# A change to a kernel

A Trainium2 kernel in Tile. Each change is traced through the code before it is run; then its result is given, and at the end why.

## The inputs

From the reference program:

~~~python
kernel_name = 'mk_xattn_ffn_d1_seqx_r2_6991c6'
~~~

The reference program's inputs, by name, type and shape:

~~~text
x: float32 [4, 1024, 512]
ctx_1024: float32 [4, 1024, 512]
L0_xattn_Wq: float32 [512, 512]
L0_xattn_bq: float32 [512]
L0_xattn_Wk: float32 [512, 512]
L0_xattn_bk: float32 [512]
L0_xattn_Wv: float32 [512, 512]
L0_xattn_bv: float32 [512]
L0_xattn_Wo: float32 [512, 512]
L0_xattn_bo: float32 [512]
L0_ffn_clip_x: float32 [1]
L0_ffn_clip_down: float32 [1]
L0_ffn_w_gate: float32 [1408, 512]
L0_ffn_w_up: float32 [1408, 512]
L0_ffn_w_down: float32 [512, 1408]
~~~

## The kernel

This version passes the check below. Parts that the changes do not touch are left out, as marked.

~~~python
# ... lines 1 to 4 stand in the diff
from concourse import bass_isa, mybir
from concourse.masks import make_identity
# ... lines 7 to 12 stand in the diff
PSUM = bass.MemoryType.PSUM
DRAM = bass.MemoryType.DRAM
P = 128
B, N, C = 4, 1024, 512
NH, D = 16, 32
FF = 1408
NCC = C // P
NIC = FF // P
QB = 256
NQB = N // QB
TEXT = NQB - 1
NT = B * N // P
TB = 512
NTB = B * N // TB
GROUPS = [(i, min(i + 4, NIC)) for i in range(0, NIC, 4)]
RESIDENT = 4
QK_SCALE = 1.0 / math.sqrt(D)
NEG = -1.0e30
EPS = 1e-5
QMAX = 127.0
MAGIC = 1.5 * 2.0**23
@with_exitstack
def kernel_body(ctx: ExitStack, tc: tile.TileContext, x, kv, Wq, bq, Wk, bk, Wv, bv, Wo, bo, clip_x, clip_down, w_gate, w_up, w_down, out):
    nc = tc.nc
    x_tok = x.rearrange("b n c -> (b n) c")
    kv_tok = kv.rearrange("b n c -> (b n) c")
    out_tok = out.rearrange("b n c -> (b n) c")
    cpool = ctx.enter_context(tc.tile_pool(name="cpool", bufs=1))
    small = ctx.enter_context(tc.tile_pool(name="small", bufs=3))
    dram = ctx.enter_context(tc.tile_pool(name="dram", bufs=1, space=DRAM))
    x1_d = dram.tile([B * N, C], F32, tag="x1_d", name="x1_d")
    h_d = [dram.tile([P, NIC, TB], F32, tag=f"h_d{i}", name=f"h_d{i}") for i in range(NTB - RESIDENT)]
    nc.scalar.preload_act_table_set("natural_log_exp_and_others")
    ident = cpool.tile([P, P], F32, tag="ident", name="ident")
    make_identity(nc, ident)
    identb = cpool.tile([P, P], BF16, tag="identb", name="identb")
    nc.vector.tensor_copy(identb, ident)
    ones = cpool.tile([P, P], F32, tag="ones", name="ones")
    nc.gpsimd.memset(ones, 1.0)
    magic_neg = cpool.tile([P, 1], F32, tag="magic_neg", name="magic_neg")
    nc.gpsimd.memset(magic_neg, -MAGIC)
    sig = {}
    for name, clip in (("x", clip_x), ("h", clip_down)):
        c = cpool.tile([P, 1], F32, tag=f"sig_{name}", name=f"sig_{name}")
        nc.scalar.dma_start(c, clip.partition_broadcast(P))
        nc.scalar.activation(c, c, AF.Exp, scale=-1.0)
        nc.vector.tensor_scalar_add(c, c, 1.0)
        nc.vector.reciprocal(c, c)
        sig[name] = c
    mv2 = cpool.tile([P, NT, 2], F32, tag="mv2", name="mv2")
    mx2 = cpool.tile([P, NT], F32, tag="mx2", name="mx2")
    mn2 = cpool.tile([P, NT], F32, tag="mn2", name="mn2")
    wgT = cpool.tile([P, NCC, FF], BF16, tag="wgT", name="wgT")
# ... lines 66 to 71 stand in the diff
        t = small.tile([P, n], F32, tag=f"rs_t{n}", name=f"t_{name}")
        r = small.tile([P, n], F32, tag=f"rs_r{n}", name=f"r_{name}")
        nc.vector.tensor_scalar_add(v, var, EPS)
        nc.scalar.activation(s, v, AF.Ln)
        nc.scalar.activation(s, s, AF.Exp, scale=-0.5)
        nc.vector.tensor_mul(t, s, s)
        nc.vector.tensor_mul(t, t, v)
        nc.vector.tensor_scalar(t, t, -0.5, 1.5, ALU.mult, ALU.add)
        nc.vector.tensor_mul(r, t, s)
        return r
    def quantise_rows(w, q, scale, n, name):
        rcp = small.tile([P, 1], F32, tag="q_rcp", name=f"rcp_{name}")
        nc.vector.tensor_reduce(scale, w, AX.X, ALU.max, apply_absolute_value=True)
        nc.vector.tensor_scalar_mul(scale, scale, 1.0 / QMAX)
        nc.vector.reciprocal(rcp, scale)
        nc.vector.tensor_scalar(w, w, rcp, -QMAX - 1.0, ALU.mult, ALU.max)
        nc.vector.tensor_scalar(w, w, QMAX, MAGIC, ALU.min, ALU.add)
        nc.vector.tensor_scalar_add(q, w, -MAGIC)
    def tensor_scale(amax_p, name):
        amax = small.tile([P, 1], F32, tag="ts_amax", name=f"amax_{name}")
        nc.gpsimd.partition_all_reduce(amax, amax_p, P, bass_isa.ReduceOp.max)
        scale = cpool.tile([P, 1], F32, tag=f"scale_{name}", name=f"scale_{name}")
        rcp = cpool.tile([P, 1], F32, tag=f"rcp_{name}", name=f"rcp_{name}")
        nc.vector.tensor_mul(scale, sig[name], amax)
        nc.vector.tensor_scalar_mul(scale, scale, 1.0 / QMAX)
        nc.vector.reciprocal(rcp, scale)
        return scale, rcp
    with ExitStack() as actx:
        ap = actx.enter_context(tc.tile_pool(name="ap", bufs=1))
        qp = actx.enter_context(tc.tile_pool(name="qp", bufs=4))
# ... lines 102 to 108 stand in the diff
        def load_block(src, c, tag, bufs=1):
            t = ld.tile([P, 2, C], F32, tag=tag, name=f"{tag}_{c}", bufs=bufs)
            nc.sync.dma_start(t, src[c * QB : (c + 1) * QB, :].rearrange("(t p) c -> p t c", p=P))
            return t
        W = {name: ap.tile([P, NCC, C], F32, tag=name, name=f"{name}_sb") for name in ("Wk", "Wv", "Wq", "Wo")}
        onesb = ap.tile([P, P], BF16, tag="onesb", name="onesb")
        nc.vector.memset(onesb, 1.0)
        idle = ps_mm.tile([P, 512], F32, tag="mm", name="idle")
        rhs = onesb.unsqueeze(1).to_broadcast([P, 4, P])
        for _ in range(24):
            nc.tensor.matmul(idle.rearrange("p (a b) -> p a b", a=4), onesb, rhs, start=True, stop=True)
        cb0 = load_block(kv_tok, 0, "cb")
        for name, w in (("Wk", Wk), ("Wv", Wv)):
            for ci in range(NCC):
                nc.sync.dma_start(W[name][:, ci, :], w[ci * P : (ci + 1) * P, :])
        xb0 = load_block(x_tok, 0, "xb")
        for name, w in (("Wq", Wq), ("Wo", Wo)):
            nc.sync.dma_start(W[name], w.rearrange("(c p) f -> p c f", p=P))
        brow = ap.tile([3 * NCC, P], F32, tag="brow", name="brow")
        for i, bias in enumerate((bq, bk, bv)):
            nc.scalar.dma_start(brow[i * NCC : (i + 1) * NCC, :], bias.rearrange("(c p) -> c p", p=P))
        bo_b = ap.tile([P, C], F32, tag="bo_b", name="bo_b")
        nc.scalar.dma_start(bo_b, bo.partition_broadcast(P))
        bqk = ap.tile([P, 3 * NCC], F32, tag="bqk", name="bqk")
        def columns_of_biases():
            pb = ps_mm.tile([P, 512], F32, tag="mm", name="pb")
            nc.tensor.matmul(pb[:, : 3 * NCC], brow, ident[: 3 * NCC, : 3 * NCC], start=True, stop=True)
            nc.vector.tensor_scalar_mul(bqk[:, :NCC], pb[:, :NCC], QK_SCALE)
            nc.vector.tensor_copy(bqk[:, NCC:], pb[:, NCC : 3 * NCC])
        def output_bias():
            bvr = wk2.tile([P, NCC, P], F32, tag="wst", name="bvr", bufs=1)
            nc.vector.tensor_copy(bvr, bqk[:, 2 * NCC :].unsqueeze(2).to_broadcast([P, NCC, P]))
            pb = ps_mm.tile([P, 512], F32, tag="mm", name="pbo")
            for cc in range(NCC):
                nc.tensor.matmul(pb, bvr[:, cc, :], W["Wo"][:, cc, :], start=(cc == 0), stop=(cc == NCC - 1))
            nc.vector.tensor_tensor(bo_b, pb, bo_b, ALU.add)
# ... lines 145 to 147 left out
        NMB = 4
# ... lines 149 to 151 left out
        Q, K, V = {}, {}, {}
        cbs, xbs = {0: cb0}, {0: xb0}
        def transposed(src, c, what):
            t = wk2.tile([P, NCC, QB], F32, tag="tT", name=f"{what}T_{c}", bufs=1)
            for i in range(2):
                pt = ps_mm.tile([P, NCC, P], F32, tag="mm", name=f"pt_{what}_{c}_{i}")
                for cc in range(NCC):
                    nc.tensor.transpose(pt[:, cc, :], src[:, i, cc * P : (cc + 1) * P], ident)
                nc.scalar.copy(t[:, :, i * P : (i + 1) * P], pt)
                yield t
        def project_rows(dst, w, b, rhs, scale, c):
            for co in range(0, NCC, 2):
                pk = ps_mm.tile([P, 2, QB], F32, tag="mm", name=f"pp_{c}_{co}")
                for a in range(2):
                    for ci in range(NCC):
                        lhs = W[w][:, ci, (co + a) * P : (co + a + 1) * P]
                        nc.tensor.matmul(pk[:, a, :], lhs, rhs[:, ci, :], start=(ci == 0), stop=(ci == NCC - 1))
                for a in range(2):
# ... lines 170 to 216 stand in the diff
        class Block:
            def __init__(self, b, qb):
                self.b, self.qb, self.c = b, qb, b * NQB + qb
                self.text = qb == TEXT
                self.keys = [b * NQB + k for k in range(NQB)] if self.text else [self.c]
                self.n = f"{b}_{qb}"
            def begin(self):
                self.oT = wk2.tile([P, NCC, QB], F32, tag="oT", name=f"oT_{self.n}", bufs=OUTS)
        class Unit:
            def __init__(self, block, g, part, parts):
                self.k, self.g, self.part, self.parts = block, g, part, parts
                self.n = f"{block.n}_{g}_{part}"
        state = {}
        def pair(name):
            return ps_sc.tile([P, 2, 2, QB], F32, tag="sc", name=name)
        def maxima(u):
            k, g = u.k, u.g
            q = Q[k.c]
            if u.part == 0:
                state[k.n, g] = small.tile([P, 2, 2, 2, 2], F32, tag="nmh", name=f"nmh_{u.n}", bufs=4)
            nmh = state[k.n, g]
            prs = [pair(f"s_{u.n}_{h}") for h in range(2)]
            if not k.text:
                for i in range(2):
                    for j in range(4):
                        nc.tensor.matmul(
                            prs[j // 2][:, j % 2, i, :], q[rows_of(j), g, i * P : (i + 1) * P], K[k.c][rows_of(j), g, :], start=True, stop=True
                        )
                for h in range(2):
                    nc.vector.tensor_reduce(nmh[:, h, :, :, 0], prs[h], AX.X, ALU.max, negate=True)
            else:
                i, half = u.part // 2, u.part % 2
                n = 2 * QB - (P if half and i == 0 else 0)
                for kk in range(2):
                    w = min(QB, n - kk * QB)
                    for j in range(4):
                        nc.tensor.matmul(
                            prs[j // 2][:, j % 2, kk, :w],
                            q[rows_of(j), g, i * P : (i + 1) * P],
                            K[k.keys[2 * half + kk]][rows_of(j), g, :w],
                            start=True,
                            stop=True,
                        )
                for h in range(2):
                    s = prs[h].rearrange("p j k q -> p j (k q)")
                    if half:
# ... lines 263 to 269 stand in the diff
                nm = small.tile([P, 4, 2], F32, tag="nm", name=f"nm_{u.n}")
                nc.vector.tensor_tensor(nm, nmh[:, :, :, 0], nmh[:, :, :, 1], ALU.min)
            else:
                nm = nmh[:, :, :, 0]
            nm = nm.rearrange("p j i -> p i j")
            nm2 = nm2s[turn[0] % NMB]
# ... lines 276 to 288 stand in the diff
            q = Q[k.c]
            prs = [pair(f"t_{u.n}_{h}") for h in range(2)]
            for j in range(4):
                rhs = nmT[j * D : j * D + 2, :].unsqueeze(1).to_broadcast([2, 2, QB])
                nc.tensor.matmul(prs[j // 2][:, j % 2, :, :], onesb[j * D : j * D + 2, :], rhs, start=True, stop=False)
            diag = k.text and u.part == TEXT
            for n in range(2):
                cols = slice(P, QB) if diag and n else slice(0, QB)
                for j in range(4):
                    nc.tensor.matmul(
                        prs[j // 2][:, j % 2, n, cols], kc[rows_of(j), g, n * P : (n + 1) * P], q[rows_of(j), g, cols], start=False, stop=(n == 1)
                    )
# ... lines 301 to 306 stand in the diff
                    nc.gpsimd.affine_select(out=d, in_=d, compare_op=ALU.is_ge, fill=0.0, base=0, pattern=[[0, 4], [1, P]], channel_multiplier=-1)
            u.pT = pT
            if u.part == 0:
                state["sum", k.n, g] = wk2.tile([P, 4, QB], F32, tag="sp", name=f"sp_{u.n}")
            sp = state["sum", k.n, g]
            for n in range(2):
                cols = slice(P, QB) if diag and n else slice(0, QB)
                if u.part == 0 and n == 0:
                    continue
                a = pT[:, :, 0, :] if u.part == 0 else sp[:, :, cols]
                nc.gpsimd.tensor_tensor(sp[:, :, cols], a, pT[:, :, n, cols], ALU.add)
        def values(u):
            k, g = u.k, u.g
            if u.part == 0:
                state["av"] = ps_av.tile([P, 2, QB], F32, tag="av", name=f"av_{u.n}")
            av = state["av"]
            diag = k.text and u.part == TEXT
            last = u.part == u.parts - 1
            va = V[k.keys[u.part]]
            for n in range(2):
                cols = slice(P, QB) if diag and n else slice(0, QB)
                for j in range(4):
                    nc.tensor.matmul(
                        av[rows_of(j), 0, cols],
                        va[:, n, g * P + j * D : g * P + (j + 1) * D],
                        u.pT[:, j, n, cols],
                        start=(u.part == 0 and n == 0),
                        stop=(last and n == 1),
                        tile_position=(0, j * D),
                        skip_group_check=True,
                    )
            if last:
                sp = state.pop(("sum", k.n, g))
                for j in range(4):
                    nc.tensor.matmul(
                        av[rows_of(j), 1, :], ones[:, :D], sp[:, j, :], start=False, stop=True, tile_position=(0, j * D), skip_group_check=True
                    )
# ... lines 344 to 493 stand in the diff
    hp = ctx.enter_context(tc.tile_pool(name="hp", bufs=RESIDENT))
    ps_g = ctx.enter_context(tc.tile_pool(name="ps_g", bufs=2, space=PSUM))
    ps_u = ctx.enter_context(tc.tile_pool(name="ps_u", bufs=2, space=PSUM))
    ps_t = ctx.enter_context(tc.tile_pool(name="ps_t", bufs=2, space=PSUM))
    ps_o = ctx.enter_context(tc.tile_pool(name="ps_o", bufs=2, space=PSUM))
    NTT = TB // P
    mean = fp.tile([P, NT], F32, tag="mean", name="mean")
    nc.vector.tensor_copy(mean, mv2[:, :, 0])
    rstd = rstd_of(mv2[:, :, 1], NT, "ln2")
    nc.vector.tensor_sub(mx2, mx2, mean)
    nc.vector.tensor_sub(mn2, mean, mn2)
    nc.vector.tensor_max(mx2, mx2, mn2)
    nc.vector.tensor_mul(mx2, mx2, rstd)
    amax_x = small.tile([P, 1], F32, tag="amax_p", name="amax_x")
    nc.vector.tensor_reduce(amax_x, mx2, AX.X, ALU.max)
# ... lines 509 to 513 left out
    def load_x1(tb, tag):
        t = f2.tile([P, NTT, C], F32, tag=tag, name=f"{tag}_{tb}")
        nc.sync.dma_start(t, x1_d[tb * TB : (tb + 1) * TB, :].rearrange("(t p) c -> p t c", p=P))
        return t
    def quantised_x(tb):
        xt = load_x1(tb, "xt")
        for t in range(NTT):
            n = tb * NTT + t
            nc.vector.tensor_scalar(xt[:, t, :], xt[:, t, :], mean[:, n : n + 1], ax[:, n : n + 1], ALU.subtract, ALU.mult)
        nc.vector.tensor_scalar(xt, xt, -QMAX - 1.0, QMAX, ALU.max, ALU.min)
        q = f2.tile([P, NTT, C], BF16, tag="xq", name=f"xq_{tb}")
        nc.vector.tensor_scalar(q, xt, MAGIC, -MAGIC, ALU.add, ALU.add)
        qT = f2.tile([P, NCC, TB], BF16, tag="xqT", name=f"xqT_{tb}")
        for cc in range(NCC):
            pt = ps_t.tile([P, TB], BF16, tag="tr", name=f"ptx_{tb}_{cc}")
            for t in range(NTT):
                nc.tensor.transpose(pt[:, t * P : (t + 1) * P], q[:, t, cc * P : (cc + 1) * P], identb)
            nc.scalar.copy(qT[:, cc, :], pt)
        return qT
    wdT = fp.tile([P, NIC, C], BF16, tag="wdT", name="wdT")
    sd = fp.tile([P, NCC], F32, tag="sd", name="sd")
    def down_unit(hc):
# ... lines 536 to 538 left out
        quantise_rows(w, q, sd[:, hc : hc + 1], FF, f"d_{hc}")
        for i0, i1 in GROUPS:
            n = i1 - i0
            pt = ps_t.tile([P, 4, P], BF16, tag="tr", name=f"ptd_{hc}_{i0}")
            for i in range(n):
                nc.tensor.transpose(pt[:, i, :], q[:, (i0 + i) * P : (i0 + i + 1) * P], identb)
            nc.scalar.copy(wdT[:, i0:i1, hc * P : (hc + 1) * P], pt[:, :n, :])
# ... lines 546 to 548 left out
    for tb in range(NTB):
        qT = nxt
        h = hp.tile([P, NIC, TB], F32, tag="h", name=f"h_{tb}")
        for ic in range(NIC):
            pg = ps_g.tile([P, TB], F32, tag="pg", name=f"pg_{tb}_{ic}")
            pu = ps_u.tile([P, TB], F32, tag="pu", name=f"pu_{tb}_{ic}")
            for ps, w in ((pg, wgT), (pu, wuT)):
                for cc in range(NCC):
                    nc.tensor.matmul(ps, w[:, cc, ic * P : (ic + 1) * P], qT[:, cc, :], start=(cc == 0), stop=(cc == NCC - 1))
            s = f3.tile([P, TB], F32, tag="silu", name=f"silu_{tb}_{ic}")
            nc.scalar.activation(s, pg, AF.Silu, scale=sg[:, ic : ic + 1])
            nc.vector.scalar_tensor_tensor(h[:, ic, :], pu, su[:, ic : ic + 1], s, ALU.mult, ALU.mult)
            for n, (i0, i1) in enumerate(GROUPS):
                if ic == i1 - 1:
                    col = tb * len(GROUPS) + n
                    nc.vector.tensor_reduce(hmax[:, col : col + 1], h[:, i0:i1, :], AX.XY, ALU.max, apply_absolute_value=True)
            if ic == NIC // 2 and tb + 1 < NTB:
# ... lines 566 to 572 left out
    amax_h = small.tile([P, 1], F32, tag="amax_p", name="amax_h")
    nc.vector.tensor_reduce(amax_h, hmax, AX.X, ALU.max)
    scale_h, rcp_h = tensor_scale(amax_h, "h")
    srow = fp.tile([P, C], F32, tag="srow", name="srow")
    psr = ps_o.tile([P, C], F32, tag="po", name="psr")
# ... lines 578 to 582 left out
    for tb in list(range(len(h_d), NTB)) + list(range(len(h_d))):
# ... lines 584 to 588 left out
        xr = load_x1(tb, "xt")
# ... lines 590 to 595 left out
        for t in range(NTT):
            po = ps_o.tile([P, C], F32, tag="po", name=f"pd_{tb}_{t}")
# ... lines 598 to 620 left out
def kernel(**inputs):
# ... lines 622 to 628 left out
    for name in _INS:
        a = _np.ascontiguousarray(inputs[name])
        arrays[f"in_{name}_dram"] = a
        args.append(nc.dram_tensor(f"in_{name}_dram", a.shape, _mybir.dt.from_np(a.dtype), kind="ExternalInput").ap())
    args.append(nc.dram_tensor("out_0_dram", (B, N, C), F32, kind="ExternalOutput").ap())
# ... lines 634 to 637 left out
~~~

## The check

Each version is built for the chip and then run in the instruction-level simulator with its race detector on. The run must end, and the outputs must be finite and agree with the reference within bounds. A version can fail by a data race, a semaphore race, a deadlock, NaN or inf, wrong values, a read of memory that it has not written, or a refusal by the build. The simulator fills memory that was never written with NaN and refuses most reads of bytes that still belong to an earlier tile. Tile gives a tile its slot at its first write; tiles of one tag take their slots in the order in which the code first writes them, while other ready work may be reordered; a deadlock over slots is found when the kernel is built.

## Change 1, to the kernel above

~~~diff
--- before.py
+++ after.py
@@ -1,4 +1,5 @@
 import math
+from collections import deque
 from contextlib import ExitStack
 import concourse.bass as bass
 import concourse.tile as tile
@@ -7,6 +8,7 @@
 from concourse._compat import with_exitstack
 F32 = mybir.dt.float32
 BF16 = mybir.dt.bfloat16
+I8 = mybir.dt.int8
 AF = mybir.ActivationFunctionType
 ALU = mybir.AluOpType
 AX = mybir.AxisListType
@@ -66,6 +68,8 @@
     wuT = cpool.tile([P, NCC, FF], BF16, tag="wuT", name="wuT")
     sg = cpool.tile([P, NIC], F32, tag="sg", name="sg")
     su = cpool.tile([P, NIC], F32, tag="su", name="su")
+    eps = cpool.tile([P, 1], F32, tag="eps", name="eps")
+    nc.gpsimd.memset(eps, EPS)
     def rstd_of(var, n, name):
         v = small.tile([P, n], F32, tag=f"rs_v{n}", name=f"v_{name}")
         s = small.tile([P, n], F32, tag=f"rs_s{n}", name=f"s_{name}")
@@ -102,7 +106,7 @@
         kp = actx.enter_context(tc.tile_pool(name="kp", bufs=7))
         ld = actx.enter_context(tc.tile_pool(name="ld", bufs=1))
         wk2 = actx.enter_context(tc.tile_pool(name="wk2", bufs=2))
-        nmp = actx.enter_context(tc.tile_pool(name="nmp", bufs=4))
+        nmp = actx.enter_context(tc.tile_pool(name="nmp", bufs=5))
         ps_sc = actx.enter_context(tc.tile_pool(name="ps_sc", bufs=3, space=PSUM))
         ps_av = actx.enter_context(tc.tile_pool(name="ps_av", bufs=1, space=PSUM))
         ps_mm = actx.enter_context(tc.tile_pool(name="ps_mm", bufs=1, space=PSUM))
@@ -170,47 +174,95 @@
                     bias = bqk[:, b + co + a : b + co + a + 1]
                     nc.scalar.activation(dst[:, co + a, :], pk[:, a, :], AF.Identity, bias=bias, scale=scale)
                 yield
-        def project_kv(c):
-            for cT in transposed(cbs.pop(c), c, "c"):
-                yield
-            if c == 0:
-                columns_of_biases()
-            if c + 1 < B * NQB:
-                cbs[c + 1] = load_block(kv_tok, c + 1, "cb")
-            K[c] = kp.tile([P, NCC, QB], F32, tag="kT", name=f"kT_{c}")
-            yield from project_rows(K[c], "Wk", NCC, cT, 1.0, c)
-            V[c] = kp.tile([P, 2, C], F32, tag="va", name=f"va_{c}")
-            for i in range(2):
-                pv = ps_mm.tile([P, 512], F32, tag="mm", name=f"pv_{c}_{i}")
-                for ci in range(NCC):
-                    nc.tensor.matmul(pv, cT[:, ci, i * P : (i + 1) * P], W["Wv"][:, ci, :], start=(ci == 0), stop=(ci == NCC - 1))
-                nc.scalar.copy(V[c][:, i, :], pv)
-                yield
-        def project_q(c, then):
-            xb = xbs.pop(c)
+        class Job:
+            def __init__(self, kind, c, then):
+                self.kind, self.c, self.then = kind, c, then
+                self.small, self.big = 0, 0
+                self.bigs = 4 if kind == "kv" else 2
+            def run_small(self):
+                src = cbs[self.c] if self.kind == "kv" else xbs[self.c]
+                if self.small == 0:
+                    if self.kind == "q":
+                        while not ready.get(self.c):
+                            background.popleft()()
+                    self.T = wk2.tile([P, NCC, QB], F32, tag="tT", name=f"{self.kind}T_{self.c}")
+                i = self.small
+                pt = ps_mm.tile([P, NCC, P], F32, tag="mm", name=f"pt_{self.kind}_{self.c}_{i}")
+                for cc in range(NCC):
+                    nc.tensor.transpose(pt[:, cc, :], src[:, i, cc * P : (cc + 1) * P], ident)
+                nc.scalar.copy(self.T[:, :, i * P : (i + 1) * P], pt)
+                self.small += 1
+                if self.kind == "kv" and self.c == 0 and self.small == 2:
+                    columns_of_biases()
+                if self.small == 2 and self.then is not None:
+                    if self.kind == "kv":
+                        cbs[self.then] = load_block(kv_tok, self.then, "cb")
+                    else:
+                        xbs[self.then] = load_block(x_tok, self.then, "xb")
+                        normalise(self.then)
+            def rows(self, dst, w, b, scale, co):
+                pk = ps_mm.tile([P, 2, QB], F32, tag="mm", name=f"pp_{self.kind}_{self.c}_{co}")
+                for a in range(2):
+                    for ci in range(NCC):
+                        lhs = W[w][:, ci, (co + a) * P : (co + a + 1) * P]
+                        nc.tensor.matmul(pk[:, a, :], lhs, self.T[:, ci, :], start=(ci == 0), stop=(ci == NCC - 1))
+                for a in range(2):
+                    bias = bqk[:, b + co + a : b + co + a + 1]
+                    nc.scalar.activation(dst[:, co + a, :], pk[:, a, :], AF.Identity, bias=bias, scale=scale)
+            def run_big(self):
+                c, i = self.c, self.big
+                if self.kind == "q":
+                    if i == 0:
+                        Q[c] = qp.tile([P, NCC, QB], F32, tag="qT", name=f"qT_{c}")
+                    self.rows(Q[c], "Wq", 0, QK_SCALE, 2 * i)
+                elif i < 2:
+                    if i == 0:
+                        K[c] = kp.tile([P, NCC, QB], F32, tag="kT", name=f"kT_{c}")
+                    self.rows(K[c], "Wk", NCC, 1.0, 2 * i)
+                else:
+                    i -= 2
+                    if i == 0:
+                        V[c] = kp.tile([P, 2, C], F32, tag="va", name=f"va_{c}")
+                    pv = ps_mm.tile([P, 512], F32, tag="mm", name=f"pv_{c}_{i}")
+                    for ci in range(NCC):
+                        nc.tensor.matmul(pv, self.T[:, ci, i * P : (i + 1) * P], W["Wv"][:, ci, :], start=(ci == 0), stop=(ci == NCC - 1))
+                    nc.scalar.copy(V[c][:, i, :], pv)
+                self.big += 1
+        background = deque()
+        ready = {}
+        def normalise(c):
             st = small.tile([P, 2, 6], F32, tag="st", name=f"st_{c}")
             mv = small.tile([P, 2, 2], F32, tag="mv", name=f"mv_{c}")
-            for i in range(2):
-                nc.vector.bn_stats(st[:, i, :], xb[:, i, :])
-                nc.vector.bn_aggr(mv[:, i, :], st[:, i, :])
-            r = rstd_of(mv[:, :, 1], 2, f"ln1_{c}")
-            for i in range(2):
-                nc.vector.tensor_scalar(xb[:, i, :], xb[:, i, :], mv[:, i, 0:1], r[:, i : i + 1], ALU.subtract, ALU.mult)
-            for yT in transposed(xb, c, "y"):
-                yield
-            if then is not None:
-                xbs[then] = load_block(x_tok, then, "xb")
-            Q[c] = qp.tile([P, NCC, QB], F32, tag="qT", name=f"qT_{c}")
-            yield from project_rows(Q[c], "Wq", 0, yT, QK_SCALE, c)
+            s = small.tile([P, 2], F32, tag="ln_s", name=f"ln_s_{c}")
+            t = small.tile([P, 2], F32, tag="ln_t", name=f"ln_t_{c}")
+            xb = xbs[c]
+            def statistics():
+                for i in range(2):
+                    nc.vector.bn_stats(st[:, i, :], xb[:, i, :])
+                    nc.vector.bn_aggr(mv[:, i, :], st[:, i, :])
+            def deviation():
+                nc.scalar.activation(s, mv[:, :, 1], AF.Ln, bias=eps)
+                nc.scalar.activation(s, s, AF.Exp, scale=-0.5)
+                v = mv[:, :, 1]
+                nc.gpsimd.tensor_scalar_add(v, v, EPS)
+                nc.gpsimd.tensor_tensor(t, s, s, ALU.mult)
+                nc.gpsimd.tensor_tensor(t, t, v, ALU.mult)
+                nc.gpsimd.tensor_scalar(t, t, -0.5, 1.5, ALU.mult, ALU.add)
+                nc.gpsimd.tensor_tensor(s, s, t, ALU.mult)
+            def apply():
+                for i in range(2):
+                    nc.vector.tensor_scalar(xb[:, i, :], xb[:, i, :], mv[:, i, 0:1], s[:, i : i + 1], ALU.subtract, ALU.mult)
+                ready[c] = True
+            background.extend((statistics, deviation, apply))
+        normalise(0)
         NC_ = B * NQB
         Q_ORDER = list(range(NC_ - 3)) + [NC_ - 1, NC_ - 3, NC_ - 2]
-        KV_STEPS, Q_STEPS = [1, 1, 4, 4, 4, 4], [1, 1, 4, 4]
+        SMALL, BIG = 1, 4
         def all_projections():
             order = []
             for c in range(NC_ - 3):
                 order += [("kv", c), ("q", c)]
-            order += [("kv", NC_ - 3), ("kv", NC_ - 2), ("q", NC_ - 1), ("kv", NC_ - 1), ("q", NC_ - 3), ("q", NC_ - 2)]
-            return order
+            return order + [("kv", NC_ - 3), ("kv", NC_ - 2), ("q", NC_ - 1), ("kv", NC_ - 1), ("q", NC_ - 3), ("q", NC_ - 2)]
         def rows_of(j):
             return slice(j * D, (j + 1) * D)
         OUTS = 3
@@ -263,7 +315,7 @@
                         nc.vector.tensor_tensor(s[:, :, n - P : n], s[:, :, n - P : n], mask.unsqueeze(1).to_broadcast([P, 2, P]), ALU.add)
                     nc.vector.tensor_reduce(nmh[:, h, :, i, half], s[:, :, :n], AX.X, ALU.max, negate=True)
         turn = [0]
-        def shifts(u):
+        def minus_maxima(u):
             k, g = u.k, u.g
             nmh = state.pop((k.n, g)).rearrange("p h j i s -> p (h j) i s")
             if k.text:
@@ -276,13 +328,16 @@
             turn[0] += 1
             nc.vector.tensor_copy(nm2[:, :, :, 0], nm)
             nc.vector.tensor_tensor(nm2[:, :, :, 1], nm, nm2[:, :, :, 0], ALU.subtract)
+            u.nm2 = nm2
+        def shifts(u):
+            k, g, nm2 = u.k, u.g, u.nm2
             pt = ps_mm.tile([P, QB], BF16, tag="mm", name=f"pn_{u.n}")
             for i in range(2):
                 nc.tensor.transpose(pt[:, i * P : (i + 1) * P], nm2[:, i, :, :].rearrange("p j d -> p (j d)"), identb)
             nmT = nmp.tile([P, QB], BF16, tag="nmT", name=f"nmT_{u.n}")
             nc.scalar.copy(nmT, pt)
             state["T", k.n, g] = nmT
-        def weights(u):
+        def weights(u, between):
             k, g = u.k, u.g
             nmT = state["T", k.n, g]
             kc = K[k.keys[u.part]]
@@ -301,6 +356,8 @@
             pT = wk2.tile([P, 4, 2, QB], F32, tag="pT", name=f"pT_{u.n}")
             for h in range(2):
                 nc.scalar.activation(pT[:, 2 * h : 2 * h + 2], prs[h], AF.Exp)
+                if h == 0:
+                    between()
             if diag:
                 for n in range(2):
                     d = pT[:, :, n, n * P : (n + 1) * P]
@@ -344,150 +401,233 @@
                 if g == 0:
                     k.begin()
                 avs = small.tile([P, 2, QB], F32, tag="avs", name=f"avs_{u.n}", bufs=2)
-                nc.scalar.copy(avs, av)
-                nc.vector.reciprocal(avs[:, 1, :], avs[:, 1, :])
-                nc.vector.tensor_tensor(k.oT[:, g, :], avs[:, 0, :], avs[:, 1, :], ALU.mult)
+                oT = k.oT
+                def quotient():
+                    nc.vector.reciprocal(avs[:, 1, :], avs[:, 1, :])
+                    nc.gpsimd.tensor_tensor(oT[:, g, :], avs[:, 0, :], avs[:, 1, :], ALU.mult)
+                return avs, av, quotient
+        later = []
         class Output:
             def __init__(self, k):
-                self.k, self.xr, self.i, self.po = k, None, 0, None
+                self.k, self.xr, self.i, self.po, self.biased = k, None, 0, None, False
             def load(self):
                 if self.xr is None:
                     self.xr = load_block(x_tok, self.k.c, "xr", bufs=2)
+                    later.append(self.add_bias)
+            def add_bias(self):
+                if not self.biased:
+                    self.biased = True
                     nc.gpsimd.tensor_tensor(self.xr, self.xr, bo_b.unsqueeze(1).to_broadcast([P, 2, C]), ALU.add)
             def products(self, po, i, ccs):
                 for cc in ccs:
                     nc.tensor.matmul(po, self.k.oT[:, cc, i * P : (i + 1) * P], W["Wo"][:, cc, :], start=(cc == 0), stop=(cc == NCC - 1))
             def take(self, po, i):
+                self.add_bias()
                 xr, t0 = self.xr, 2 * self.k.c
                 nc.vector.tensor_tensor(xr[:, i, :], po, xr[:, i, :], ALU.add)
-                st = small.tile([P, 6], F32, tag="st2", name=f"st2_{self.k.n}_{i}")
-                nc.vector.bn_stats(st, xr[:, i, :])
-                nc.vector.bn_aggr(mv2[:, t0 + i, :], st)
+                name = f"st2_{self.k.n}_{i}"
+                def statistics():
+                    st = small.tile([P, 6], F32, tag="st2", name=name)
+                    nc.vector.bn_stats(st, xr[:, i, :])
+                    nc.vector.bn_aggr(mv2[:, t0 + i, :], st)
+                    nc.vector.tensor_reduce(mx2[:, t0 + i : t0 + i + 1], xr[:, i, :], AX.X, ALU.max)
+                    nc.vector.tensor_reduce(mn2[:, t0 + i : t0 + i + 1], xr[:, i, :], AX.X, ALU.min)
                 if i == 1:
-                    nc.vector.tensor_reduce(mx2[:, t0 : t0 + 2], xr, AX.X, ALU.max)
-                    nc.vector.tensor_reduce(mn2[:, t0 : t0 + 2], xr, AX.X, ALU.min)
                     nc.gpsimd.dma_start(x1_d[t0 * P : (t0 + 2) * P, :].rearrange("(t p) c -> p t c", p=P), xr)
+                return statistics
             def step(self):
                 po = ps_mm.tile([P, 512], F32, tag="mm", name=f"po_{self.k.n}_{self.i}")
                 self.products(po, self.i, range(NCC))
-                self.take(po, self.i)
+                background.appendleft(self.take(po, self.i))
                 self.i += 1
+        quantised = [False]
         def weight_unit(n):
             src, dst, scales, what = (w_gate, wgT, sg, "g") if n % 2 == 0 else (w_up, wuT, su, "u")
             ic = n // 2
+            scale = scales[:, ic : ic + 1]
             w = wk2.tile([P, C], F32, tag="wst", name=f"w_{what}_{ic}", bufs=1)
+            w8 = wk2.tile([P, C], I8, tag="w8", name=f"w8_{what}_{ic}", bufs=1)
+            q = wk2.tile([P, C], BF16, tag="wqt", name=f"wq_{what}_{ic}", bufs=1)
+            rcp = small.tile([P, 1], F32, tag="q_rcp", name=f"rcp_{what}_{ic}")
+            quantised[0] = False
             nc.sync.dma_start(w, src[ic * P : (ic + 1) * P, :])
-            q = wk2.tile([P, C], BF16, tag="wqt", name=f"wq_{what}_{ic}")
-            quantise_rows(w, q, scales[:, ic : ic + 1], C, f"{what}_{ic}")
-            pw = ps_mm.tile([P, NCC, P], BF16, tag="mm", name=f"pw_{what}_{ic}")
-            for cc in range(NCC):
-                nc.tensor.transpose(pw[:, cc, :], q[:, cc * P : (cc + 1) * P], identb)
-            nc.vector.tensor_copy(dst[:, :, ic * P : (ic + 1) * P], pw)
+            def largest():
+                nc.vector.tensor_reduce(scale, w, AX.X, ALU.max, apply_absolute_value=True)
+                nc.vector.tensor_scalar_mul(scale, scale, 1.0 / QMAX)
+                nc.vector.reciprocal(rcp, scale)
+            def quantise():
+                nc.scalar.activation(w8, w, AF.Identity, scale=rcp)
+                nc.gpsimd.tensor_copy(q, w8)
+                quantised[0] = True
+            def transpose():
+                pw = ps_mm.tile([P, NCC, P], BF16, tag="mm", name=f"pw_{what}_{ic}")
+                for cc in range(NCC):
+                    nc.tensor.transpose(pw[:, cc, :], q[:, cc * P : (cc + 1) * P], identb)
+                nc.scalar.copy(dst[:, :, ic * P : (ic + 1) * P], pw)
+            return largest, quantise, transpose
         units = []
         for b in range(B):
             for qb in range(NQB) if b < B - 1 else (0, TEXT, 1, 2):
                 k = Block(b, qb)
                 parts = NQB if k.text else 1
                 units += [Unit(k, g, part, parts) for g in range(NCC) for part in range(parts)]
-        T_LAG, V_LAG = 4, 6
+        T_LAG, V_LAG = 5, 6
         n_img, n_text = NCC * TEXT, NCC * NQB
         last_of = {c: max(n for n, u in enumerate(units) if c in u.k.keys) for c in range(NC_)}
-        order = all_projections()
-        then = dict(zip(Q_ORDER, Q_ORDER[1:] + [None]))
-        pending, done, spent = [], set(), 0
-        for kind, c in order:
-            gen = project_kv(c) if kind == "kv" else project_q(c, then[c])
-            costs = KV_STEPS if kind == "kv" else Q_STEPS
-            pending += [(kind, c, i, cost, gen) for i, cost in enumerate(costs)]
-        TOTAL = sum(p[3] for p in pending)
+        then_q = dict(zip(Q_ORDER, Q_ORDER[1:] + [None]))
+        jobs = [Job(kind, c, then_q[c] if kind == "q" else (c + 1 if c + 1 < NC_ else None)) for kind, c in all_projections()]
+        done, spent = set(), 0
+        at_small, at_big = 0, 0
         KV_BUFS = 7
-        def may_project(n):
-            kind, c, i, _, _ = pending[0]
-            if kind == "q" or c < KV_BUFS or i < 2:
+        def can_small():
+            return at_small < len(jobs) and at_small <= at_big + 1
+        def small_step():
+            nonlocal at_small, spent
+            jobs[at_small].run_small()
+            spent += SMALL
+            if jobs[at_small].small == 2:
+                at_small += 1
+        def can_big(n):
+            if at_big == len(jobs) or at_small <= at_big:
+                return False
+            j = jobs[at_big]
+            if j.kind == "q" or j.c < KV_BUFS:
                 return True
-            return last_of[c - KV_BUFS] + (T_LAG if i < 4 else V_LAG) < n
-        def project():
-            nonlocal spent
-            kind, c, i, cost, gen = pending.pop(0)
-            next(gen)
-            spent += cost
-            if i == len(KV_STEPS if kind == "kv" else Q_STEPS) - 1:
-                done.add((kind, c))
+            return last_of[j.c - KV_BUFS] + (T_LAG if j.big < 2 else V_LAG) < n
+        def big_step():
+            nonlocal at_big, spent
+            j = jobs[at_big]
+            j.run_big()
+            spent += BIG
+            if j.big == j.bigs:
+                done.add((j.kind, j.c))
+                at_big += 1
         def need(kind, c, n):
             while (kind, c) not in done:
-                assert may_project(n)
-                project()
+                if at_small <= at_big:
+                    small_step()
+                else:
+                    assert can_big(n)
+                    big_step()
         def target(n):
-            first = sum(KV_STEPS + Q_STEPS)
+            first, n = 6 * BIG + 4 * SMALL, n + 1.5
             if n < n_img:
                 return first + (NQB - 1) * first * n / n_img
-            t = NQB * first * (1 + (n - n_img) / (n_img + n_text))
-            late = 2 * sum(Q_STEPS)
-            n1 = len(units) - n_text - 2 * NCC
-            return min(t, TOTAL - late + max(0, n - n1) * late / n_text)
-        outputs, shifts_due = [], []
-        weights_left = list(range(2 * NIC))
+            return NQB * first * (1 + (n - n_img) / (n_img + n_text))
+        outputs = []
         def step_output():
             outputs[0].step()
             if outputs[0].i == 2:
                 outputs.pop(0)
                 for o in outputs[:2]:
                     o.load()
-        def other(n):
-            if outputs:
+        def large(n):
+            if n < LATE:
+                if outputs and (len(outputs) > 1 or spent + BIG >= target(n)):
+                    step_output()
+                elif can_big(n) and spent < target(n):
+                    big_step()
+                elif outputs:
+                    step_output()
+                elif can_big(n) and spent < target(n) + 3 * BIG:
+                    big_step()
+                else:
+                    return False
+            elif n % 2 == 0 and n < len(units):
+                return False
+            elif can_big(n):
+                big_step()
+            elif outputs:
                 step_output()
-            elif weights_left and n % 4 == 0:
-                weight_unit(weights_left.pop(0))
             else:
                 return False
             return True
-        actx.enter_context(tc.manual_schedule(engines={mybir.EngineType.PE}))
+        LATE = len(units) - n_text - NCC
+        E = mybir.EngineType
+        actx.enter_context(tc.manual_schedule(engines={E.PE, E.DVE, E.Activation, E.Pool}))
         tail = Output(units[-1].k)
+        weight_stages, n_weights = deque(), 0
+        last_small = None
         for n in range(len(units) + V_LAG):
+            previous = units[n - 1] if 0 < n <= len(units) else None
             if n < len(units):
                 u = units[n]
                 need("kv", u.k.keys[u.part], n)
                 need("q", u.k.c, n)
                 maxima(u)
                 if u.part == u.parts - 1:
-                    shifts_due.append((n, u))
-            if shifts_due and shifts_due[0][0] < n:
-                shifts(shifts_due.pop(0)[1])
+                    minus_maxima(u)
+            if n == 1:
+                output_bias()
+            full = large(n)
+            for f in later:
+                f()
+            later.clear()
+            if background:
+                f = background.popleft()
+                f()
+                if background and f.__name__ in ("deviation", "quantise"):
+                    background.popleft()()
+            def shifts_of_previous():
+                if previous is not None and previous.part == previous.parts - 1:
+                    shifts(previous)
+            def weights_now():
+                if T_LAG <= n < len(units) + T_LAG:
+                    weights(units[n - T_LAG], shifts_of_previous)
+                else:
+                    shifts_of_previous()
+            def values_now():
+                if n < V_LAG:
+                    return None
+                u = units[n - V_LAG]
+                if u.part == u.parts - 1 and u.g == 0:
+                    while len(outputs) >= OUTS:
+                        step_output()
+                if u is units[-1]:
+                    tail.load()
+                    while outputs:
+                        step_output()
+                    for f in background:
+                        f()
+                    background.clear()
+                    po = pair("po_tail").rearrange("p a b c -> p a (b c)")
+                    for i in range(2):
+                        tail.products(po[:, i, :], i, range(NCC - 1))
+                    tail.po = po
+                return values(u)
+            if full:
+                weights_now()
+                ends = values_now()
             else:
-                other(n)
+                ends = values_now()
+                weights_now()
+            if weight_stages and quantised[0]:
+                weight_stages.popleft()()
+            elif can_small():
+                small_step()
+            if n > n_img and n_weights < 2 * NIC and not weight_stages and len(background) < 2:
+                stages = weight_unit(n_weights)
+                background.extend(stages[:2])
+                weight_stages.append(stages[2])
+                n_weights += 1
+            if n < LATE and spent + BIG < target(n) and can_big(n + 1):
+                big_step()
+            if ends is not None:
+                avs, av, quotient = ends
+                nc.scalar.copy(avs, av)
+                later.append(quotient)
             if n >= V_LAG:
                 u = units[n - V_LAG]
-                if u.part == u.parts - 1:
-                    if u.g == 0:
-                        while len(outputs) >= OUTS:
-                            step_output()
-                    if u is units[-1]:
-                        tail.load()
-                        while outputs:
-                            step_output()
-                        po = pair("po_tail").rearrange("p a b c -> p a (b c)")
-                        for i in range(2):
-                            tail.products(po[:, i, :], i, range(NCC - 1))
-                values(u)
                 if u.part == u.parts - 1 and u.g == NCC - 1 and u is not units[-1]:
                     outputs.append(Output(u.k))
                     for o in outputs[:2]:
                         o.load()
-            if pending and spent + 4 < target(n) and may_project(n):
-                project()
-            if n == 1:
-                output_bias()
-            if T_LAG <= n < len(units) + T_LAG:
-                weights(units[n - T_LAG])
-            if pending and spent < target(n) and may_project(n + 1):
-                project()
-            elif n >= T_LAG:
-                other(n)
+        for f in later:
+            f()
         for i in range(2):
-            tail.products(po[:, i, :], i, [NCC - 1])
-            tail.take(po[:, i, :], i)
-        while weights_left:
-            weight_unit(weights_left.pop(0))
+            tail.products(tail.po[:, i, :], i, [NCC - 1])
+            tail.take(tail.po[:, i, :], i)()
+        assert n_weights == 2 * NIC and not weight_stages and not background
     fp = ctx.enter_context(tc.tile_pool(name="fp", bufs=1))
     f2 = ctx.enter_context(tc.tile_pool(name="f2", bufs=2))
     f3 = ctx.enter_context(tc.tile_pool(name="f3", bufs=3))
~~~

### Trace

1. Inventory, in diff order.
   - `deque`, the name `I8`, and an `eps` tile in `cpool`, memset on Pool.
   - `nmp` bufs 4 to 5.
   - Generators become `Job`; tag `tT` goes from one slot to two; `normalise` queues `statistics`, `deviation`, `apply`.
   - `shifts` is split into `minus_maxima` and `shifts`; `weights` takes `between`.
   - `values` returns `avs, av, quotient`, so the write of `oT` is deferred.
   - `Output` gets a deferred bias add and deferred statistics on `xr`, tag bufs 2.
   - `weight_unit` goes through the int8 tile `w8`; `wqt` has one slot.
   - `T_LAG` 4 to 5, new `can_small`, `can_big`, `large`; manual schedule on PE, DVE, Activation and Pool; new main loop with the list `later`.

2. Space, in bytes per partition.
   - `cpool` is about 24704 and `small` about 6848.
   - `ap` is about 38208 (four W tiles 32768, `nm2s` 2048, the rest small; mask and `nm2s` inferred from use, as their lines are left out).
   - `qp` 16384, `kp` 57344, `ld` 16384.
   - `wk2` is 8192 + 2048 + 12288 + 16384 + 8192 + 1024 + 512 = 48640; `nmp` 2560.
   - The sum is 211072 against about 208 KiB, the usable size in the Trainium skill's SBUF page. It fits by about 1.8 KB.
   - PSUM: `sc` 3 x 2 banks, `av` 1, `mm` 1, eight in all.

3. Operands. `quotient` on Pool reads `avs` and writes `oT`, both SBUF. `deviation` on Pool touches `s`, `t`, `mv`, all SBUF. `eps` is written before the first Ln. The int8 output of `nc.scalar.activation(w8, w, AF.Identity, scale=rcp)` lies in SBUF; the largest product is about 127. The Trainium skill does not say how that conversion rounds, so this leaves a small doubt on values.

4. Does `tT` run out? `can_small` demands `at_small <= at_big + 1`, so only the T of jobs `at_big` and `at_big + 1` live. Two slots suffice.

5. Does `nmT` run out? At iteration n, `weights(n-5)` issues its reads of nmT(n-5), then `between` writes nmT(n-1). Live at worst after a text block: the text one plus four image ones, five slots. A text unit's shift comes at n0+4 and its first weights at n0+5. Closed by `bufs=5` and `T_LAG` 5.

6. K and V slots: `last_of[j.c - KV_BUFS] + T_LAG < n` means the last weights on that K are already issued; V uses 6. For c = 15, last_of[8] is 80, so K from n = 86 and V from n = 87; the maxima of unit 89 already read that K, and `need` asks for the whole block at unit 91. It holds.

7. Weight tiles: `weight_unit` runs only with `not weight_stages`, so the earlier transpose of `q` is already issued and `quantise` has already read `w`. One slot each is enough.

8. Can `xr` deadlock on deferred statistics? A new load waits for the old tile's `statistics`. A step inside `large` is followed in the same iteration by `background.popleft()`, and `appendleft` put the statistics first. Only the `while len(outputs) >= OUTS` loop could stack them. Outputs arrive at least 4 iterations apart and need two steps, with priority when two wait, so three are not reached. No cycle found there.

9. Who writes `oT[:, 3, :]` before `products` reads it? Before the change, `values` wrote `k.oT` on the spot and the Output was appended afterwards. Now the end of an iteration does `nc.scalar.copy(avs, av)`, `later.append(quotient)`, and then, for g = 3, `outputs.append(Output(u.k))`. The next iteration runs `full = large(n)` and only afterwards `for f in later: f()`. Can `large` step the fresh output?

10. First trips by hand. Units: 28 per b, 112 in all. `first` = 28.
    - n = 0: kv0 and q0 give spent 28, then one small, 29.
    - Through n = 9, spent reaches 90; block 0 (units 0-3) is appended at n = 3 + 6 = 9.
    - n = 10: target is 28 + 84·11.5/12 = 108.5; 90 + 4 is below it and `can_big` holds, so a projection is taken. The quotient follows.
    - Block 1 is appended at n = 13. At n = 14 target is 126 and spent is 118, so a projection again. These trips are safe by luck of the budget.

11. Last trips. `LATE` = 112 - 16 - 4 = 92. The order for b = 3 is qb 0 (units 84-87), text (88-103), qb 1 (104-107), qb 2 (108-111).
    - By `need("q", 14, 108)` the last job in the list is complete, so `can_big` is False from then on.
    - The odd iterations 93 to 107 serve at most four remaining projections and the outputs of blocks 11 and 12, eight turns for at most eight steps.
    - Block 15's output is appended at n = 109. n = 110 is even and below 112, nothing. n = 111 and n = 112 take its two steps. `outputs` is empty.
    - n = 113: `values` on unit 107, g = 3 of block 13. Its quotient goes into `later`, and `Output` of block 13 is appended.
    - n = 114: no maxima. `large(114)`: not below `LATE`; `n % 2 == 0 and n < len(units)` is False; `can_big` is False; `elif outputs: step_output()`.

12. That step issues `products(po, 0, range(NCC))`, whose cc = 3 matmul reads `self.k.oT[:, 3, 0:128]`. The tile was first written by g = 0's quotient; slices 0 to 2 exist, and slice 3 is written only by the quotient still waiting in `later`. In program order the read precedes the only write, so Tile has no writer for it to wait on and treats the later write as following the read. Nothing swaps them. The bytes are left over from an earlier `oT` tile in that slot of the three.

13. Does a guard cover it? `take` calls `add_bias` for the deferred bias, but nothing flushes `quotient`. Only the tail holds back `NCC - 1` until after the closing `for f in later` loop. Other blocks may meet it earlier, if `spent + BIG >= target(n)` on the iteration after an append while no older output waits.

14. Weighing. Space is tight but fits, slots hold, and int8 rounding is a minor doubt. The read of unwritten slice 3 of `oT` follows from trace order on every schedule, at n = 114 at the latest. The simulator should refuse it as bytes of an earlier tile, before any output is compared. The forecast is a failure by a read of memory this tile never wrote.

Verdict before the run: it reads memory that it has not written, or goes out of bounds (chance of passing: 8 in 100).

### Result

The version read memory that it had not written, or went out of bounds.

~~~text
RuntimeError: Attempt to read data for sbuf tensor oT_3_1_7902 (id: 710) accessed memory that's potentially conflicting with
  - oT_2_3_5957 (line 276, id: 570)
~~~

## Trying a fix

Steps 9 to 12 found this fault. `oT_3_1_7902` (id 710) is block 13's `oT`; its slice 3 is read at n = 114 before its `quotient`. `oT_2_3` (line 276, id 570) is block 11's tile, three allocations earlier in the slots.

~~~diff
--- before.py
+++ after.py
@@ -560,8 +560,8 @@
             if n == 1:
                 output_bias()
-            full = large(n)
             for f in later:
                 f()
             later.clear()
+            full = large(n)
             if background:
                 f = background.popleft()
~~~

Flushing `later` before `large(n)` puts every pending `quotient` ahead of the products that read it, for all blocks. An `add_bias` queued inside `large` waits until the next iteration, but `take` forces it if needed sooner. No tile or count changes, and `oT` still needs three slots. What remains is whatever the stopped run hid, chiefly the int8 rounding of the gate and up weights. Chance of passing: 80 in 100.

The patched version passed the check.

The run confirms the cure: each pending `quotient` is now issued before `large(n)` can step its output. It was a simulator run, not one on a chip. A flush of `later` at the head of `step_output` is another place to mend, not run.

## Why change 1 failed

A read must follow its write in program order, since Tile makes it wait only for writers already issued; the stated check refuses most reads of bytes still held by an earlier tile. Before the change, `values` wrote `k.oT` at once, ahead of the append. The code puts the read first, so a chip would multiply an earlier tile's leftover bytes into the output: real harm (not run).

The trace in hindsight. The forecast of a failure was right, and by the true cause. Steps 9, 11 and 12 decided it.

Step 6 is false: "last_of[8] is 80". The test is `c in u.k.keys`, and a text block's units all carry all four keys, so it is 83. The argument of `can_big` must then reach 89 for K and 90 for V, still in time: the closing `can_big(n + 1)` at n = 88 admits K's first step ahead of the maxima of unit 89, and the whole block is due at unit 91.

Step 8 is false in "with priority when two wait": from `LATE` on, `can_big(n)` is tested before `outputs`. It is also false in "Only the `while len(outputs) >= OUTS` loop could stack them": the tail's `while outputs:` loop can as well, although by its turn at n = 117 the output of block 13 has had both steps, at n = 114 and 115.

Step 13's earlier meeting is likely absent, since the first refusal names block 13's tile. Step 2 partly rests on left-out lines. The first result leaves the int8 rounding doubt of step 3 open; the patched version keeps that code and met the bounds in the simulator.

To carry over. When a change defers a tile's write into a callback list, check that the list is run before anything that can consume the tile, or that whatever announces the tile as ready is deferred behind the write. Trace the drained last iterations, where no other work delays the consumer.
